# A change to a kernel

A Trainium2 kernel in raw Bass. Each change is traced through the code before it is run; then its result is given, and at the end why.

## The inputs

From the reference program:

~~~python
kernel_name = 'mk_vit_tower_cls_d1_tok_img1024_r4_1208ae'
~~~

The reference program's inputs, by name, type and shape:

~~~text
x: float32 [8, 64, 256, 4]
cls_tok: float32 [1, 1, 256]
L0_tok_Wq_w: float32 [64, 64]
L0_tok_Wq_b: float32 [64]
L0_tok_Wk_w: float32 [64, 64]
L0_tok_Wk_b: float32 [64]
L0_tok_Wv_w: float32 [64, 64]
L0_tok_Wv_b: float32 [64]
L0_tok_w_bias: float32 [256, 256]
L0_tok_out_w: float32 [256, 256]
L0_tok_out_b: float32 [256]
L0_tok_ln_g: float32 [256]
L0_tok_ln_b: float32 [256]
L0_tok_local_mask: bool [256, 256]
L0_attn_w_qkv: float32 [256, 3072]
L0_attn_reattn_w: float32 [16, 16]
L0_attn_ln_gamma: float32 [16]
L0_attn_ln_beta: float32 [16]
L0_attn_w_out: float32 [1024, 256]
L0_attn_b_out: float32 [256]
L0_ffn_w_gate: float32 [1024, 256]
L0_ffn_w_up: float32 [1024, 256]
L0_ffn_w_down: float32 [256, 1024]
~~~

## The kernel

This version passes the check below. Parts that the changes do not touch are left out, as marked.

~~~python
from contextlib import ExitStack
import concourse.bass as bass
from concourse import mybir
F32 = mybir.dt.float32
BF16 = mybir.dt.bfloat16
U8 = mybir.dt.uint8
U32 = mybir.dt.uint32
ALU = mybir.AluOpType
ACT = mybir.ActivationFunctionType
AX = mybir.AxisListType.X
P = 128
B = 8
T = 256
TT = T // P
M = 256
MC = M // P
# ... lines 17 to 19 left out
HP = H // 2
# ... lines 21 to 31 left out
NO = HP // 2
FI = 1024
# ... lines 34 to 38 left out
QMAX = 127.0
QEPS = 1e-5
# ... lines 41 to 52 left out
        self.sem, self.n = sem, len(steps)
        self.order = {s: i + 1 for i, s in enumerate(steps)}
        assert len(self.order) == self.n
    def at(self, b, step):
        return b * self.n + self.order[step]
    def before(self, b, step):
        return b * self.n + self.order[step] - 1
def is_(b, n):
    return isinstance(b, int) and b == n
def build(nc, t):
    with ExitStack() as ctx:
        def sb(name, shape, dt=F32):
            return ctx.enter_context(nc.sbuf_tensor(name, shape, dt))
        def sem(name):
            return ctx.enter_context(nc.semaphore(name))
        def stage(name, steps):
            return Stage(sem(name), steps)
# ... lines 70 to 92 left out
        w_gate = sb("w_gate", [P, MC, FI], BF16)
        w_up = sb("w_up", [P, MC, FI], BF16)
# ... lines 95 to 100 left out
        xt = sb("xt", [P, MC, T])
        xr = sb("xr", [P, TT, M])
        kv = sb("kv", [P, TT, MC, 2, P])
        th = sb("th", [P, MC, T])
# ... lines 105 to 135 left out
        sqb = sb("sqb", [P, 2, 1024])
# ... lines 137 to 154 left out
        obias = sb("obias", [P, HP])
        ot = sb("ot", [P, HP, T + 1])
        otc = sb("otc", [P, HP, B])
# ... lines 158 to 162 left out
        rs_f = sb("rs_f", [P, TT])
        xf = xn
# ... lines 165 to 172 stand in the diff
        s2 = sb("s2", [P, TT])
        s2u = sb("s2u", [P, TT])
        cd = sb("cd", [P, TT])
# ... lines 176 to 179 left out
        big = [ctx.enter_context(nc.psum_tensor(f"big{i}", [P, 1024], F32)) for i in range(3)]
        small = ctx.enter_context(nc.psum_tensor("small", [P, 1024], F32))
        bank = [big[2][:, 0:512], big[2][:, 512:1024], small[:, 0:512], small[:, 512:1024]]
        projected = [big[2], small]
        def mix_place(n):
            return big[(n + 2) % 3]
# ... lines 186 to 192 stand in the diff
        s_w3 = sem("s_w3")
        s_xt = sem("s_xt")
        s_xr = sem("s_xr")
        s_pg = [sem(f"s_pg{hf}") for hf in range(2)]
        s_sh = [[sem(f"s_sh{slot}{part}") for part in range(2)] for slot in range(2)]
# ... lines 198 to 208 stand in the diff
        setup_dve = stage("setup_dve", [
            "ones", "nh", "er", "ack", "hbq", "cst", "cag", "cve", "wb", "cn", "ct",
# ... lines 211 to 213 left out
        setup_act = stage("setup_act", ["ew", "qc"])
        setup_pe = stage("setup_pe", ["ct", "q", "k", "v", "z", "tot"])
        setup_pool = stage("setup_pool", ["crs"] + [(x, i) for i in range(3) for x in ("r", "w", "c")])
        pairs, grps, mixes = range(HP), range(NGRP), range(NMIX)
        pe_a = stage("pe_a", [("kv", 0), ("kv", 1), "q", "den", "num", "h", "xt"])
        act_a = stage("act_a", [("ek", 0), ("ek", 1), "tanh", "xt"])
        dve_a = stage("dve_a", [("kv", 0), ("kv", 1), "rd", "t", "y", "h1", ("st", 0), ("st", 1), ("ag", 0),
                                ("ag", 1), "ve", ("n", 0), ("n", 1), ("st2", 0), ("st2", 1), ("ag2", 0),
                                ("ag2", 1), "ve2", ("n2", 0), ("n2", 1)])
        pool_a = stage("pool_a", ["res", ("ekv", 0), ("ekv", 1), "rs", "g", "b", "rs2"])
        pool_h = stage("pool_h", ["hold"])
        pool_x = stage("pool_x", ["xnv"])
        pool_r = stage("pool_r", [x for n in mixes for x in [(y, n) for y in ("x", "yy", "w")]
                                  + (["qx", "qyy", "qw", "cyy", "cw"] if n == 4 else [])])
        pe_s = stage("pe_s", [("qk", 0), "class", ("s", 0), ("qk", 1)]
                     + [x for p in pairs[1:] for x in ([("qk", p + 1)] if p < HP - 1 else []) + [("s", p)]] + ["pt"])
        act_s = stage("act_s", [("q", 0)] + [x for p in pairs for x in
# ... lines 231 to 257 left out
        ff = ffn_stages("f", TT)
        fc = ffn_stages("fc", 1)
# ... lines 260 to 294 left out
        def _(sp):
            def load(b):
# ... lines 297 to 300 left out
                if not is_(b, 0):
                    sp.dma_start(xt[:], t["x_t"][b]).then_inc(s_xt, 16)
# ... lines 303 to 322 left out
            def store(b):
                for tt in range(TT):
                    sp.wait_ge(ff["dve"].sem, ff["dve"].at(b, ("o", tt)))
# ... lines 326 to 335 left out
            sp.dma_start(xt[:], t["x_t"][0]).then_inc(s_xt, 16)
# ... lines 337 to 351 left out
            sp.wait_ge(fc["dve"].sem, fc["dve"].at(0, ("o", 0)))
            sp.dma_start(out_d[:, 0, :], h3[0:B, 0, :]).then_inc(s_out, 16)
            sp.wait_ge(s_out, 16 * (B * TT + 1))
# ... lines 355 to 363 stand in the diff
                    last.then_inc(pe_a.sem, 1)
            def mixer_q(b):
                if not is_(b, 0):
                    pe.wait_ge(dve_s.sem, dve_s.at(b - 1, "pckt"))
                for c in range(MC):
                    last = mm(bank[2][:, c * T:(c + 1) * T], w_q_tok[:], xt[:, c, :], start=True, stop=True)
                last.then_inc(pe_a.sem, 1)
            def mixer_sums(b):
                pe.wait_ge(act_a.sem, act_a.at(b, ("ek", 1)))
                pe.wait_ge(dve_a.sem, dve_a.at(b, ("kv", 1)))
                if not is_(b, 0) and not is_(b, 1):
                    pe.wait_ge(act_o.sem, act_o.at(b - 2, ("o", 1, NO - 1)))
# ... lines 376 to 383 left out
            def mixer_out(b):
                pe.wait_ge(dve_a.sem, dve_a.at(b, "y"))
                pe.wait_ge(act_a.sem, act_a.at(b, "tanh"))
# ... lines 387 to 393 left out
            def mixer_turn(b):
                for tt in range(TT):
# ... lines 396 to 398 left out
                    for c in range(MC):
# ... lines 400 to 406 stand in the diff
                    pe.wait_ge(setup_dve.sem, setup_dve.at(0, "mean"))
                def class_scores():
                    if not is_(b, 0):
                        pe.wait_ge(dve_r.sem, dve_r.at(b - 1, ("a", NMIX - 3)))
                    for it in range(TT):
                        for c in range(MC):
                            mm(big[1][:, it * H:(it + 1) * H], xnt[:, c, it * P:(it + 1) * P],
                               u_q[:, c, :], start=(c == 0), stop=(c == MC - 1))
                    for c in range(MC):
                        last = mm(big[1][0:H, 64:64 + T], u_k[:, c, :], xnt[:, c, :],
                                  start=(c == 0), stop=(c == MC - 1))
                    last.then_inc(pe_s.sem, 1)
                def qk(p):
                    if p >= 2:
                        pe.wait_ge(act_s.sem, act_s.at(b, ("q", p - 2)))
                    elif p == 1:
# ... lines 423 to 432 left out
                def dots(p):
                    pe.wait_ge(act_s.sem, act_s.at(b, ("q", p)))
                    if p >= 2:
                        pe.wait_ge(act_s.sem, act_s.at(b, ("e", p - 2)))
                    elif p == 1:
                        pe.wait_ge(dve_s.sem, dve_s.at(b, "sq"))
                    elif not is_(b, 0):
                        pe.wait_ge(dve_r.sem, dve_r.at(b - 1, ("a", NMIX - 1)))
                    for it in range(TT):
                        for j in range(2):
                            last = mm(big[p % 2][:, (j * TT + it) * T:(j * TT + it + 1) * T],
# ... lines 444 to 449 left out
                if first_project:
                    first_project()
                dots(0)
                qk(1)
# ... lines 454 to 459 stand in the diff
                pe.wait_ge(dve_s.sem, dve_s.at(b, "sq"))
# ... lines 461 to 478 left out
            def mix_heads(b, n):
                it, jt, hf = group(n)
# ... lines 481 to 487 stand in the diff
                        pe.wait_ge(dve_a.sem, dve_a.at(b + 1, "y"))
                    else:
                        pe.wait_ge(act_o.sem, act_o.at(b - 1, ("o", 1, NO - 1)))
# ... lines 491 to 494 left out
                for i in range(IB // 2):
                    ib = hf * (IB // 2) + i
                    for half in ((0, 64), (64, P)):
                        j = slice(it * T + jt * P + half[0], it * T + jt * P + half[1])
                        for k_hi in range(2):
                            rows = slice(k_hi * 64, k_hi * 64 + 64)
                            last = mm(mix_place(n)[half[0]:half[1], k_hi * 512 + i * 64:k_hi * 512 + (i + 1) * 64],
                                      pg[rows, ib, j], w_rows[rows, it, ib, :], start=True, stop=True)
                last.then_inc(pe_r.sem, 1)
            def values(b, tt, hf):
                if (tt, hf) == (0, 0):
                    pe.wait_ge(pool_x.sem, pool_x.at(b, "xnv"))
                    if not is_(b, 0):
                        pe.wait_ge(ff["dve"].sem, ff["dve"].at(b - 1, ("o", 0)))
                elif (tt, hf) == (0, 1):
                    if not is_(b, 0):
                        pe.wait_ge(ff["dve"].sem, ff["dve"].at(b - 1, ("o", 1)))
# ... lines 512 to 522 left out
            def attend(b, it, g):
                cols = slice(0, P + 2) if it == 0 else mixed(it)
                n = cols.stop - cols.start
                if g == 0:
                    pe.wait_ge(dve_r.sem, dve_r.at(b, "ca" if it == 0 else ("a", NMIX - 1)))
                    if it == 0:
                        if is_(b, 0):
                            pe.wait_ge(setup_dve.sem, setup_dve.at(0, "one_col"))
                        pe.wait_ge(act_v.sem, act_v.at(b, (1, 1)))
                if it == 1 and g == 1 and not is_(b, B - 1) and not is_(b, B - 2):
                    pe.wait_ge(dve_a.sem, dve_a.at(b + 2, ("kv", 0)))
                if it == 0 and g == 1 and not is_(b, B - 1):
                    pe.wait_ge(act_a.sem, act_a.at(b + 1, "xt"))
                if g >= 2:
                    pe.wait_ge(act_o.sem, act_o.at(b, ("o", it, g - 2)))
                for q in range(2):
                    for j in range(2):
                        h = 4 * g + 2 * q + j
                        for jt in range(TT):
                            last = mm(o_bank(it, g)[j * DH:(j + 1) * DH, q * T:q * T + n],
                                      v[:, jt, h * DH:(h + 1) * DH], an[:, jt, h // 2, cols, h % 2],
                                      start=(jt == 0), stop=(jt == TT - 1))
                last.then_inc(pe_o.sem, 1)
            def project(b, it):
                pe.wait_ge(act_o.sem, act_o.at(b, ("o", it, NO - 1)))
                if it == 1 and not is_(b, B - 1):
                    pe.wait_ge(dve_s.sem, dve_s.at(b + 1, "pckt"))
                    if not is_(b, B - 2):
                        pe.wait_ge(act_a.sem, act_a.at(b + 2, "tanh"))
                dst = bank[2][:, it * M:(it + 1) * M]
                for p in range(HP):
                    mm(dst, ot[:, p, in_ot(it)], w_out[:, p, :], start=(p == 0), stop=False)
# ... lines 555 to 578 stand in the diff
                                          w[:, c, hf * 512:(hf + 1) * 512], start=(c == 0), stop=(c == MC - 1))
                        last.then_inc(st["pe"].sem, 1)
                def turn_h(tt):
                    pe.wait_ge(st["dve"].sem, st["dve"].at(b, ("r2", tt)))
                    if tt and not is_(b, B - 1):
                        pe.wait_ge(act_v.sem, act_v.at(b + 1, (0, 0)))
                    elif tt:
                        pe.wait_ge(st["dve"].sem, st["dve"].at(b, ("o", tt - 1)))
                    elif st is fc:
                        pe.wait_ge(ff["dve"].sem, ff["dve"].at(B - 1, ("o", 1)))
                    for k in range(FK):
                        last = nc.tensor.transpose(bank3_bf[:, k * P:k * P + rows], hq[0:rows, k * P:(k + 1) * P],
                                                   ident_bf[0:rows, 0:rows])
                    last.then_inc(st["pe"].sem, 1)
                def down(tt):
                    pe.wait_ge(st["act"].sem, st["act"].at(b, ("ht", tt)))
                    for k in range(FK):
                        last = mm(bank[3][0:rows, 0:M], hqt[:, k, 0:rows], w_down[:, k, :],
                                  start=(k == 0), stop=(k == FK - 1))
                    last.then_inc(st["pe"].sem, 1)
                return turn_x, gate_up, turn_h, down
# ... lines 600 to 633 left out
            def iteration(b, do_scores, do_mixer):
                mix_heads(b, 3)
                if not is_(b, 0):
                    ffn(b - 1, ff, P, TT)[-1](1)
# ... lines 638 to 645 left out
                if do_scores:
                    mixer_turn(b + 1)
                attend(b, 0, 0)
# ... lines 649 to 667 stand in the diff
                project(b, 1)
                turn_h(0)
                if do_mixer:
                    mixer_out(b + 2)
                down(0)
                turn_x(1)
                gate_up(1)
                if do_scores:
                    begin_mixing(b + 1)
                turn_h(1)
                if not do_scores:
                    down(1)
            pe.wait_ge(s_w1, 16 * len(SETUP_MIXER))
            mixer_kv(0)
# ... lines 682 to 684 left out
            mixer_out(0)
            setup_class_qk()
# ... lines 687 to 695 stand in the diff
            begin_mixing(0)
            iteration(0, True, True)
# ... lines 698 to 705 left out
            turn_x, gate_up, turn_h, down = ffn(0, fc, B, 1)
            turn_x(0)
            gate_up(0)
            turn_h(0)
            down(0)
        @block.scalar
        def _(act):
            A = nc.scalar.activation
            def mixer_tanh(b):
# ... lines 715 to 719 left out
                A(th[:], bank[2][:, :].rearrange("p (c l) -> p c l", c=MC), ACT.Tanh, bias=half_bq[:, 0:1],
                  scale=0.5).then_inc(act_a.sem, 1)
            def mixer_exp(b):
                for st in range(TT):
                    act.wait_ge(dve_a.sem, dve_a.at(b, ("kv", st)))
                    A(kv[:, st, :, 0, :], kv[:, st, :, 0, :], ACT.Exp).then_inc(act_a.sem, 1)
            def mixer_turned(b):
                act.wait_ge(pe_a.sem, pe_a.at(b, "xt"))
                if not is_(b, 0):
                    act.wait_ge(pe_s.sem, pe_s.at(b - 1, ("s", HP - 1)))
                    act.wait_ge(pool_x.sem, pool_x.at(b - 1, "xnv"))
                A(xnt[:], bank[2][:, :].rearrange("p (c l) -> p c l", c=MC), ACT.Copy).then_inc(act_a.sem, 1)
            def scores(b, before_last=None):
                def q(p):
                    act.wait_ge(pe_s.sem, pe_s.at(b, ("qk", p)))
                    A(qk_t[:, p % 2, :, :], projected[p % 2][:, :].rearrange("p (w l) -> p w l", w=2)[:, :, 0:T],
                      ACT.Copy).then_inc(act_s.sem, 1)
                q(0)
                for p in pairs:
                    g = p // 2
                    if p < HP - 1:
                        q(p + 1)
                    elif before_last:
                        before_last()
                    act.wait_ge(dve_s.sem, dve_s.at(b, ("nb", p)))
                    if not (is_(b, 0) and g < 2):
                        act.wait_ge(s_sh[g % 2][p % 2], 16 * 2 * (b * 2 + g // 2))
                    for j in range(2):
                        for it in range(TT):
                            h = 2 * p + j
                            last = A(pst[:, g % 2, h % GH, it * T:(it + 1) * T],
                                     big[p % 2][:, (j * TT + it) * T:(j * TT + it + 1) * T], ACT.Exp,
                                     bias=nb[:, h, it:it + 1], scale=SCALE, accum_out=sums[:, h, it:it + 1])
                    last.then_inc(act_s.sem, 1)
                    act.wait_ge(dve_s.sem, dve_s.at(b, ("d", p)))
                    hs = slice(2 * p, 2 * p + 2)
                    A(eck[:, hs, :], dck[:, hs, :], ACT.Exp).then_inc(act_s.sem, 1)
                act.wait_ge(dve_s.sem, dve_s.at(b, "nq"))
                if not is_(b, 0):
                    act.wait_ge(pe_r.sem, pe_r.at(b - 1, "ca"))
                A(pq[:], sqc[:], ACT.Exp, bias=nq[:, 0:1], scale=SCALE, accum_out=sumq[:, 0:1]).then_inc(act_s.sem, 1)
            def square(b, n):
# ... lines 762 to 764 left out
                if n < 2 and not is_(b, 0):
                    act.wait_ge(ff["dve"].sem, ff["dve"].at(b - 1, ("r2", n)))
                A(sqb[:, n % 2, :], mix_place(n)[:, :], ACT.Square, scale=0.5).then_inc(act_r.sem, 1)
            def root(b, n):
# ... lines 769 to 771 left out
                A(y0[:, n % 2, :], var[:, n % 2, :], ACT.Ln, bias=eps_re[:, 0:1]).then_inc(act_r.sem, 1)
                act.wait_ge(act_r.sem, act_r.at(b, ("ln", n)))
                A(y0[:, n % 2, :], y0[:, n % 2, :], ACT.Exp, scale=-0.5).then_inc(act_r.sem, 1)
            def begin_mixing(b):
# ... lines 776 to 781 left out
                A(s257, bank[2][0:H, 64:64 + T + 1], ACT.Square, scale=0.5).then_inc(act_r.sem, 1)
                square(b, 1)
            def mix(b, do_scores):
                for n in mixes[1:]:
# ... lines 786 to 792 left out
                    elif n == 3:
                        act.wait_ge(pe_r.sem, pe_r.at(b, "cv"))
                        A(cvar, bank[3][0:H, 0:T + 1], ACT.Identity, bias=eps_re[0:H, 0:1]).then_inc(act_r.sem, 1)
                        A(cln, bank[3][0:H, 0:T + 1], ACT.Ln, bias=eps_re[0:H, 0:1]).then_inc(act_r.sem, 1)
                        act.wait_ge(act_r.sem, act_r.at(b, "cln"))
                        A(cln, cln, ACT.Exp, scale=-0.5).then_inc(act_r.sem, 1)
                        act.wait_ge(dve_r.sem, dve_r.at(b, "qv"))
                        A(qln[:], qvar[:], ACT.Ln, bias=eps_re[:, 0:1]).then_inc(act_r.sem, 1)
                        act.wait_ge(act_r.sem, act_r.at(b, "qln"))
                        A(qy0[:], qln[:], ACT.Exp, scale=-0.5).then_inc(act_r.sem, 1)
# ... lines 803 to 810 left out
            def attend(b, it, g):
                act.wait_ge(pe_o.sem, pe_o.at(b, ("o", it, g)))
                if g == 0 and not is_(b, 0):
                    act.wait_ge(pool_o.sem, pool_o.at(b - 1, "oc"))
                    act.wait_ge(pe_o.sem, pe_o.at(b - 1, ("out", it)))
                if it == 0:
                    for q in range(2):
                        p = 2 * g + q
                        last = A(obias[:, p:p + 1], o_bank(it, g)[:, q * T + ONE:q * T + ONE + 1], ACT.Copy,
                                 scale=beta[:, p:p + 1])
                    last.then_inc(act_o.sem, 1)
                    act.wait_ge(act_o.sem, act_o.at(b, ("ob", g)))
                dst = slice(0, P + 1) if it == 0 else in_ot(it)
                n = dst.stop - dst.start
                for q in range(2):
                    p = 2 * g + q
                    last = A(ot[:, p, dst], o_bank(it, g)[:, q * T:q * T + n], ACT.Identity, bias=obias[:, p:p + 1],
                             scale=gamma[:, p:p + 1])
                last.then_inc(act_o.sem, 1)
            def values(b, tt, hf):
                if (tt, hf) == (0, 0) and not is_(b, 0):
                    act.wait_ge(pe_o.sem, pe_o.at(b - 1, ("o", 1, NO - 1)))
                act.wait_ge(pe_v.sem, pe_v.at(b, (tt, hf)))
# ... lines 834 to 846 stand in the diff
                if tt:
                    act.wait_ge(st["pe"].sem, st["pe"].at(b, ("dn", tt - 1)))
                A(hqt[:, :, 0:rows], bank3_bf[:, 0:FK * P].rearrange("p (k l) -> p k l", k=FK)[:, :, 0:rows],
                  ACT.Copy).then_inc(st["act"].sem, 1)
            def iteration(b, do_scores, do_mixer):
                mix(b, do_scores)
                if do_scores:
# ... lines 854 to 870 stand in the diff
            for dst, src in SETUP_ACT:
# ... lines 872 to 875 left out
            A(ew_t[:], ew_t[:], ACT.Exp).then_inc(setup_act.sem, 1)
# ... lines 877 to 879 left out
            A(v[:, 0, :], big[0][:, :], ACT.Copy).then_inc(setup_act.sem, 1)
            mixer_turned(0)
            scores(0)
# ... lines 883 to 887 left out
                iteration(b, True, True)
# ... lines 889 to 895 stand in the diff
            V = nc.vector
            def norm_stats(b, st, src, rows, tiles, stats, mv, ve, names):
                s, a, e = names
                c, r = slice(tiles[0], tiles[-1] + 1), slice(0, rows)
                for tt in tiles:
                    V.bn_stats(stats[r, tt, :], src[r, tt, :]).then_inc(st.sem, 1)
                dve.wait_ge(st.sem, st.at(b, (s, tiles[-1])))
                V.memset(ve[r, c], 0.0)
                for tt in tiles:
                    V.bn_aggr(mv[r, tt, :], stats[r, tt, :]).then_inc(st.sem, 1)
                dve.wait_ge(st.sem, st.at(b, (a, tiles[-1])))
                V.tensor_scalar(ve[r, c], mv[r, c, 1], EPS_LN, None, ALU.add).then_inc(st.sem, 1)
            def norm_apply(b, st, src, dst, rows, tiles, mv, rs, pool_st, pool_step):
                dve.wait_ge(pool_st.sem, pool_st.at(b, pool_step))
                r = slice(0, rows)
                for tt in tiles:
                    V.tensor_scalar(dst[r, tt, :], src[r, tt, :], mv[r, tt, 0:1], rs[r, tt:tt + 1],
                                    ALU.subtract, ALU.mult).then_inc(st.sem, 1)
            def mixer_in(b):
                if not is_(b, 0):
                    dve.wait_ge(pe_a.sem, pe_a.at(b - 1, "num"))
                for st in range(TT):
                    dve.wait_ge(pe_a.sem, pe_a.at(b, ("kv", st)))
                    V.tensor_tensor(kv[:, st, :, :, :].rearrange("p c a d -> p c (a d)"),
                                    bank[st][:, :].rearrange("p (c x) -> p c x", c=MC),
                                    b_kv[:, :].unsqueeze(1).to_broadcast([P, MC, 2 * P]), ALU.add)\
                        .then_inc(dve_a.sem, 1)
            def mixer_y(b):
# ... lines 924 to 929 left out
                dve.wait_ge(act_a.sem, act_a.at(b, "tanh"))
# ... lines 931 to 936 left out
            def mixer_out(b):
# ... lines 938 to 941 left out
                V.tensor_tensor(h2[:].rearrange("p t m -> p (t m)"), bank[2][:, :],
                                xr[:].rearrange("p t m -> p (t m)"), ALU.add).then_inc(dve_a.sem, 1)
                dve.wait_ge(dve_a.sem, dve_a.at(b, "h1"))
                norm_stats(b, dve_a, h2, P, range(TT), st_a, mv_a, ve_a, ("st", "ag", "ve"))
            def mixer_first_norm(b):
                norm_apply(b, dve_a, h2, h2, P, range(TT), mv_a, rs_a, pool_a, "rs")
            def mixer_stats(b):
                dve.wait_ge(pool_a.sem, pool_a.at(b, "b"))
# ... lines 950 to 956 stand in the diff
                    .then_inc(dve_s.sem, 1)
                V.tensor_copy(sqc[:, 0:T], big[1][0:H, 64:64 + T]).then_inc(dve_s.sem, 1)
# ... lines 959 to 962 left out
                if first:
                    first()
                def total(p):
                    hs = slice(2 * p, 2 * p + 2)
                    dve.wait_ge(act_s.sem, act_s.at(b, ("eck", p)))
                    V.tensor_tensor(pst[:, p // 2 % 2, 2 * (p % 2):2 * (p % 2) + 2, SUM:SUM + TT],
                                    sums[:, hs, :], eck[:, hs, :], ALU.add).then_inc(dve_s.sem, 1)
# ... lines 970 to 978 left out
                for p in pairs:
                    hs = slice(2 * p, 2 * p + 2)
                    dve.wait_ge(pe_s.sem, pe_s.at(b, ("s", p)))
                    V.reduce_max(mx[:, hs, :], big[p % 2][:, :].rearrange("p (h t l) -> p h t l", h=2, t=TT), AX)\
# ... lines 983 to 985 left out
                                           op0=ALU.mult, op1=ALU.min).then_inc(dve_s.sem, 1)
# ... lines 987 to 992 stand in the diff
                        finish_group(p // 2 - 1)
                    if p in between:
                        between[p]()
                total(HP - 1)
                finish_group(NGRP - 1)
                dve.wait_ge(act_s.sem, act_s.at(b, "eq"))
# ... lines 999 to 1013 left out
            def mix(b, do_scores):
# ... lines 1015 to 1027 left out
                for n in mixes:
# ... lines 1029 to 1037 left out
                    V.scalar_tensor_tensor(out=rstd[:, n % 2, :], in0=nww[:, n % 2, :], scalar=-3.0, in1=y0[:, n % 2, :],
                                           op0=ALU.add, op1=ALU.mult).then_inc(dve_r.sem, 1)
# ... lines 1040 to 1060 left out
            def project(b, it):
                dve.wait_ge(pe_o.sem, pe_o.at(b, ("out", it)))
                if it == 0:
                    dve.wait_ge(pool_h.sem, pool_h.at(b, "hold"))
                    if not is_(b, 0):
                        dve.wait_ge(s_out, 16 * TT * b)
                V.tensor_tensor(h3[:, it, :], bank[2][:, it * M:(it + 1) * M], hold[:, it, :], ALU.add)\
                    .then_inc(dve_o.sem, 1)
# ... lines 1069 to 1071 left out
            def ffn_norm(b, st, rows, tt):
                s, r, c = st["dve"], slice(0, rows), slice(tt, tt + 1)
                if st is ff and tt == 0 and not is_(b, B - 1):
                    dve.wait_ge(pe_a.sem, pe_a.at(b + 1, "xt"))
                norm_apply(b, s, h3, xf, rows, [tt], mv_f, rs_f, st["pool"], ("rs", tt))
                dve.wait_ge(s.sem, s.at(b, ("n", tt)))
                V.tensor_reduce(am[r, c], xf[r, tt, :], AX, ALU.max, apply_absolute_value=True).then_inc(s.sem, 1)
                dve.wait_ge(s.sem, s.at(b, ("am", tt)))
                V.tensor_scalar(am[r, c], am[r, c], QEPS, 1.0 / QMAX, ALU.max, ALU.mult).then_inc(s.sem, 1)
                dve.wait_ge(s.sem, s.at(b, ("amc", tt)))
                V.reciprocal(sx[r, c], am[r, c]).then_inc(s.sem, 1)
            def ffn_quant(b, st, rows, tt):
                s, r, c = st["dve"], slice(0, rows), slice(tt, tt + 1)
                dve.wait_ge(s.sem, s.at(b, ("sx", tt)))
                if not is_(b, 0):
                    dve.wait_ge(st["pe"].sem, st["pe"].at(b - 1, ("xt", tt)))
                V.tensor_scalar(xf[r, tt, :], xf[r, tt, :], sx[r, c], ROUND, ALU.mult, ALU.add)\
                    .then_inc(s.sem, 1)
# ... lines 1090 to 1100 stand in the diff
                ffn_quant(b, st, rows, tt)
                if after:
                    after()
            def ffn_h(b, st, rows, tt, between=None, after_hh=None, after_ah=None):
                s, r, c = st["dve"], slice(0, rows), slice(tt, tt + 1)
# ... lines 1106 to 1115 stand in the diff
                    after_hh()
                dve.wait_ge(s.sem, s.at(b, ("hh", tt)))
                V.tensor_reduce(ah[r, c], w, AX, ALU.max, apply_absolute_value=True).then_inc(s.sem, 1)
# ... lines 1119 to 1129 stand in the diff
                V.tensor_scalar(w, w, s2u[r, c], ROUND, ALU.mult, ALU.add).then_inc(s.sem, 1)
                dve.wait_ge(s.sem, s.at(b, ("r1", tt)))
                if tt:
                    dve.wait_ge(st["pe"].sem, st["pe"].at(b, ("ht", tt - 1)))
                V.tensor_scalar(hq[r, :], w, ROUND, None, ALU.subtract).then_inc(s.sem, 1)
            def ffn_out(b, st, rows, tt):
                s, r = st["dve"], slice(0, rows)
                dve.wait_ge(st["pe"].sem, st["pe"].at(b, ("dn", tt)))
                V.scalar_tensor_tensor(out=h3[r, tt, :], in0=bank[3][r, 0:M], scalar=cd[r, tt:tt + 1],
                                       in1=h3[r, tt, :], op0=ALU.mult, op1=ALU.add).then_inc(s.sem, 1)
            def iteration(b, do_scores, do_mixer):
                mix(b, do_scores)
                h3_0 = dve_o.sem, dve_o.at(b, ("h3", 0))
                if do_scores:
# ... lines 1144 to 1157 stand in the diff
                ffn_stats(b, ff, P, 1, (dve_o.sem, dve_o.at(b, ("h3", 1))))
                if do_scores:
                    row_scales(b + 1, 0)
                ffn_norm(b, ff, P, 1)
                ffn_quant(b, ff, P, 1)
                ffn_out(b, ff, P, 0)
                if do_scores:
                    row_scales(b + 1, 1)
                if do_mixer:
                    mixer_out(b + 2)
                ffn_h(b, ff, P, 1, None, (lambda: mixer_first_norm(b + 2)) if do_mixer else None,
                      (lambda: variance(b + 1, 0)) if do_scores else None)
                if not do_scores:
                    ffn_out(b, ff, P, 1)
# ... lines 1172 to 1238 left out
            then(V.tensor_tensor(v_gamma, bank[3][:, 0:HP], gamma[:], ALU.mult))
            then(V.tensor_tensor(vbt[:, :, H], bank[3][:, 0:HP], beta[:], ALU.mult))
            done("vg")
            then(V.tensor_tensor(vbt[:, :, 0:H], sel, v_gamma.unsqueeze(2).to_broadcast([P, HP, H]), ALU.mult))
            dve.wait_ge(s_w3, 16 * len(SETUP_FFN))
            for i in range(3):
                then(V.tensor_reduce(w_mean[:, i:i + 1], raw[i], mybir.AxisListType.XY, ALU.add,
# ... lines 1246 to 1248 left out
            then(V.tensor_scalar(w_mean[:], bank[3][:, M:M + 3], 1.0 / (FI * M), None, ALU.mult))
            done("mean")
# ... lines 1251 to 1258 stand in the diff
            mixer_out(1)
            mixer_first_norm(1)
# ... lines 1261 to 1268 left out
            V.tensor_tensor(h3[0:B, 0, :], bank[2][0:B, 0:M], cls_row[0:B, :], ALU.add).then_inc(dve_c.sem, 1)
            ffn_x(0, fc, B, 0, (dve_c.sem, dve_c.at(0, "h3")))
            ffn_h(0, fc, B, 0)
            ffn_out(0, fc, B, 0)
        @block.gpsimd
        def _(pool):
# ... lines 1275 to 1280 left out
            def power(b, st, src, ve, rs, rows, c, step):
                pool.wait_ge(src.sem, src.at(b, step))
                G.tensor_tensor(rs[0:rows, c], ve[0:rows, c], neg_half[0:rows, c], ALU.pow).then_inc(st.sem, 1)
            def residual(b):
# ... lines 1285 to 1287 left out
                G.tensor_tensor(xr[:], xr[:], tok_out_b[:].unsqueeze(1).to_broadcast([P, TT, M]), ALU.add)\
                    .then_inc(pool_a.sem, 1)
            def mixer_values(b):
                for st in range(TT):
                    pool.wait_ge(act_a.sem, act_a.at(b, ("ek", st)))
                    G.tensor_tensor(kv[:, st, :, 1, :], kv[:, st, :, 1, :], kv[:, st, :, 0, :], ALU.mult)\
# ... lines 1294 to 1300 stand in the diff
                pool.wait_ge(pool_a.sem, pool_a.at(b, "g"))
                G.tensor_tensor(h2[:], h2[:], tok_b[:].unsqueeze(1).to_broadcast([P, TT, M]), ALU.add)\
                    .then_inc(pool_a.sem, 1)
            def mixer_norm(b):
                power(b, pool_a, dve_a, ve_a, rs_a, P, slice(0, TT), "ve2")
            def copy_xn(b):
                pool.wait_ge(act_a.sem, act_a.at(b, "xt"))
# ... lines 1308 to 1312 left out
            def newton(b, n):
                x, w, y = nwx[:, n % 2, :], nww[:, n % 2, :], y0[:, n % 2, :]
                pool.wait_ge(dve_r.sem, dve_r.at(b, ("v", n)))
                G.tensor_tensor(x, var[:, n % 2, :], eps_re[:, 0:1].to_broadcast([P, 64]), ALU.add)\
# ... lines 1317 to 1321 left out
            def newton_class(b):
                pool.wait_ge(dve_r.sem, dve_r.at(b, "qv"))
                G.tensor_tensor(qx[:], qvar[:], eps_re[:, 0:1].to_broadcast([P, TT]), ALU.add).then_inc(pool_r.sem, 1)
# ... lines 1325 to 1351 left out
            def class_columns(b):
                pool.wait_ge(act_o.sem, act_o.at(b, ("o", 0, NO - 1)))
# ... lines 1354 to 1356 left out
                G.tensor_copy(ackc[:, bass.ds(b, 1)], ack[:, T:T + 1]).then_inc(pool_o.sem, 1)
# ... lines 1358 to 1366 stand in the diff
                if do_scores:
                    copy_xn(b + 1)
                class_columns(b)
                power(b, ff["pool"], ff["dve"], ve_f, rs_f, P, slice(0, 1), ("ve", 0))
                if do_scores:
                    class_probability(b + 1)
                if do_mixer:
                    residual(b + 2)
                    mixer_values(b + 2)
                if do_scores:
                    keep(b + 1)
                power(b, ff["pool"], ff["dve"], ve_f, rs_f, P, slice(1, 2), ("ve", 1))
                if do_scores:
                    scale_weights(b + 1)
                if do_mixer:
                    mixer_out(b + 2)
            pool.wait_ge(setup_dve.sem, setup_dve.at(0, "cve"))
            G.tensor_tensor(rs_f[:, 0:1], ve_f[:, 0:1], neg_half[:, 0:1], ALU.pow).then_inc(setup_pool.sem, 1)
# ... lines 1385 to 1391 stand in the diff
            for i, w in enumerate((w_gate, w_up, w_down)):
                G.tensor_scalar(raw[i], raw[i], w_scale[:, i:i + 1], ROUND, ALU.mult, ALU.add)\
                    .then_inc(setup_pool.sem, 1)
                pool.wait_ge(setup_pool.sem, setup_pool.at(0, ("r", i)))
                G.tensor_scalar(raw[i], raw[i], -ROUND, 1.0, ALU.add, ALU.mult).then_inc(setup_pool.sem, 1)
# ... lines 1397 to 1462 left out
~~~

## The check

Each version is built for the chip and then run in the instruction-level simulator with its race detector on. The run must end, and the outputs must be finite and agree with the reference within bounds. A version can fail by a data race, a semaphore race, a deadlock, NaN or inf, wrong values, a read of memory that it has not written, or a refusal by the build. The simulator fills memory that was never written with NaN and refuses most reads of bytes that still belong to an earlier tile.

## Change 1, to the kernel above

~~~diff
--- before.py
+++ after.py
@@ -165,8 +165,6 @@
         am = sb("am", [P, TT])
         sx = sb("sx", [P, TT])
         cg = sb("cg", [P, TT])
-        cg_half = sb("cg_half", [P, TT])
-        cgu = sb("cgu", [P, TT])
         ah = sb("ah", [P, TT])
         hm = sb("hm", [P, TT])
         cu = sb("cu", [P, TT])
@@ -186,7 +184,10 @@
         def o_bank(it, g):
             return bank[(3, 2)[g % 2] if it == 0 else (3, 0)[g % 2]]
         bank3_bf = bank[3].bitcast(BF16)
+        bank2_bf = bank[2].bitcast(BF16)
         big0_bf = big[0][:, :].bitcast(BF16)
+        def turned_x(ahead):
+            return bank2_bf[:, T * 2:T * 2 + MC * P] if ahead else big0_bf[:, 0:MC * P]
         s_w1 = sem("s_w1")
         s_w = sem("s_w")
         s_w2 = sem("s_w2")
@@ -198,11 +199,11 @@
         s_out = sem("s_out")
         def ffn_stages(tag, tiles):
             each = range(tiles)
-            x_part = ["st", "ag", "ve", "n", "am", "amc", "sx", "q1", "q2", "cg", "cgh", "cu", "cgu"]
-            h_part = ["t", "hh", "ah", "th", "s2", "s2u", "cd", "r1", "r2"]
+            x_part = ["st", "ag", "ve", "n", "am", "amc", "sx", "q1", "q2", "cg", "cu"]
+            h_part = ["hh", "ah", "th", "s2", "s2u", "cd", "r1", "r2"]
             return dict(
                 pe=stage(f"pe_{tag}", [(x, tt) for tt in each for x in ("xt", "g", "gu", "ht", "dn")]),
-                act=stage(f"act_{tag}", [(x, tt) for tt in each for x in ("xt", "tanh", "ht")]),
+                act=stage(f"act_{tag}", [(x, tt) for tt in each for x in ("xt", "silu", "ht")]),
                 dve=stage(f"dve_{tag}", [(x, 0) for x in x_part + h_part] + [(x, tt) for tt in each[1:] for x in x_part]
                           + [("o", 0)] + [(x, tt) for tt in each[1:] for x in h_part + ["o"]]),
                 pool=stage(f"pool_{tag}", [("rs", tt) for tt in each]))
@@ -355,9 +356,9 @@
         @block.tensor
         def _(pe):
             mm = nc.tensor.matmul
-            def mixer_kv(b):
+            def mixer_kv(b, tiles=range(TT)):
                 pe.wait_ge(s_xt, 16 * (b + 1))
-                for st in range(TT):
+                for st in tiles:
                     for c in range(MC):
                         last = mm(bank[st][:, c * T:(c + 1) * T], xt[:, c, st * P:(st + 1) * P], w_kv_tok[:],
                                   start=True, stop=True)
@@ -400,7 +401,7 @@
                         last = mm(bank[2][:, c * T + tt * P:c * T + (tt + 1) * P],
                                   xn[:, tt, c * P:(c + 1) * P], to_place[:], start=True, stop=True)
                 last.then_inc(pe_a.sem, 1)
-            def scores(b, first_project=None):
+            def scores(b, first_project=None, before_last=None):
                 pe.wait_ge(act_a.sem, act_a.at(b, "xt"))
                 if is_(b, 0):
                     pe.wait_ge(dve_a.sem, dve_a.at(b, "h1"))
@@ -454,6 +455,8 @@
                 for p in pairs[1:]:
                     if p < HP - 1:
                         qk(p + 1)
+                    elif before_last:
+                        before_last()
                     dots(p)
             def turn_class(b):
                 pe.wait_ge(dve_s.sem, dve_s.at(b, ("pck", NGRP - 1)))
@@ -481,7 +484,10 @@
                 if n >= 3:
                     pe.wait_ge(dve_r.sem, dve_r.at(b, ("a", n - 3)))
                 elif n and not is_(b, 0):
-                    pe.wait_ge(ff["dve"].sem, ff["dve"].at(b - 1, (("t", "hh")[n - 1], 1)))
+                    if n == 1:
+                        pe.wait_ge(ff["act"].sem, ff["act"].at(b - 1, ("silu", 1)))
+                    else:
+                        pe.wait_ge(ff["dve"].sem, ff["dve"].at(b - 1, ("hh", 1)))
                 elif n == 0:
                     pe.wait_ge(act_s.sem, act_s.at(b, ("e", HP - 1)))
                     if not is_(b, B - 1):
@@ -555,24 +561,24 @@
                 mm(dst, ack[:, it * P:(it + 1) * P], z_cls[:], start=False, stop=True).then_inc(pe_o.sem, 1)
             def ffn(b, st, rows, tiles):
                 def turn_x(tt):
+                    ahead = st is ff and tt == 0 and not is_(b, B - 1)
                     if tt:
                         pe.wait_ge(st["dve"].sem, st["dve"].at(b, ("hh", tt - 1)))
                     elif st is fc:
                         pe.wait_ge(ff["dve"].sem, ff["dve"].at(B - 1, ("hh", 1)))
-                    elif not is_(b, B - 1):
-                        pe.wait_ge(act_s.sem, act_s.at(b + 1, ("e", HP - 2)))
                     pe.wait_ge(st["dve"].sem, st["dve"].at(b, ("q2", tt)))
                     for c in range(MC):
-                        last = nc.tensor.transpose(big0_bf[:, c * P:c * P + rows],
+                        last = nc.tensor.transpose(turned_x(ahead)[:, c * P:c * P + rows],
                                                    xq[0:rows, tt, c * P:(c + 1) * P], ident_bf[0:rows, 0:rows])
                     last.then_inc(st["pe"].sem, 1)
-                def gate_up(tt):
+                def gate_up(tt, parts=(0, 1)):
                     pe.wait_ge(st["act"].sem, st["act"].at(b, ("xt", tt)))
                     if st is ff and tt == 0 and is_(b, 0):
                         pe.wait_ge(setup_pool.sem, setup_pool.at(0, ("c", 2)))
-                    for k, w in enumerate((w_gate, w_up)):
-                        if k and st is ff and tt == 0 and not is_(b, B - 1):
-                            pe.wait_ge(act_s.sem, act_s.at(b + 1, ("e", HP - 1)))
+                    for k in parts:
+                        w = (w_gate, w_up)[k]
+                        if st is ff and tt == 0 and not is_(b, B - 1):
+                            pe.wait_ge(act_s.sem, act_s.at(b + 1, ("e", HP - 2 + k)))
                         for hf in range(2):
                             for c in range(MC):
                                 last = mm(big[k][0:rows, hf * 512:(hf + 1) * 512], xqt[:, c, tt * P:tt * P + rows],
@@ -649,19 +655,22 @@
                 attend(b, 0, 1)
                 attend(b, 0, 2)
                 attend(b, 0, 3)
+                turn_x, gate_up, turn_h, down = ffn(b, ff, P, TT)
                 if do_scores:
-                    scores(b + 1, lambda: project(b, 0))
+                    scores(b + 1, lambda: project(b, 0), (lambda: mixer_kv(b + 2, [0])) if do_mixer else None)
                 else:
                     project(b, 0)
-                turn_x, gate_up, turn_h, down = ffn(b, ff, P, TT)
                 turn_x(0)
-                gate_up(0)
+                if do_mixer:
+                    mixer_kv(b + 2, [1])
+                attend(b, 1, 0)
+                gate_up(0, [0])
+                attend(b, 1, 1)
+                gate_up(0, [1])
                 if do_scores:
                     turn_class(b + 1)
-                if do_mixer:
-                    mixer_kv(b + 2)
-                for g in range(NO):
-                    attend(b, 1, g)
+                attend(b, 1, 2)
+                attend(b, 1, 3)
                 if do_mixer:
                     mixer_q(b + 2)
                     mixer_sums(b + 2)
@@ -687,9 +696,9 @@
             mixer_turn(0)
             setup_class_value()
             setup_totals()
-            scores(0)
+            scores(0, None, lambda: mixer_kv(1, [0]))
+            mixer_kv(1, [1])
             turn_class(0)
-            mixer_kv(1)
             mixer_q(1)
             mixer_sums(1)
             mixer_out(1)
@@ -834,13 +843,16 @@
                 A(v[:, tt, hf * 512:(hf + 1) * 512], bank[3][:, :], ACT.Copy).then_inc(act_v.sem, 1)
             def ffn_x(b, st, rows, tt):
                 act.wait_ge(st["pe"].sem, st["pe"].at(b, ("xt", tt)))
+                ahead = st is ff and tt == 0 and not is_(b, B - 1)
                 A(xqt[:, :, tt * P:tt * P + rows],
-                  big0_bf[:, 0:MC * P].rearrange("p (c l) -> p c l", c=MC)[:, :, 0:rows],
+                  turned_x(ahead).rearrange("p (c l) -> p c l", c=MC)[:, :, 0:rows],
                   ACT.Copy).then_inc(st["act"].sem, 1)
-            def ffn_tanh(b, st, rows, tt):
+            def ffn_silu(b, st, rows, tt):
+                if tt == 0:
+                    nc.scalar.preload_act_table_set("silu_and_others")
                 act.wait_ge(st["pe"].sem, st["pe"].at(b, ("g", tt)))
-                act.wait_ge(st["dve"].sem, st["dve"].at(b, ("cgh", tt)))
-                A(sqb[0:rows, tt, :], big[0][0:rows, :], ACT.Tanh, scale=cg_half[0:rows, tt:tt + 1])\
+                act.wait_ge(st["dve"].sem, st["dve"].at(b, ("cg", tt)))
+                A(sqb[0:rows, tt, :], big[0][0:rows, :], ACT.Silu, scale=cg[0:rows, tt:tt + 1])\
                     .then_inc(st["act"].sem, 1)
             def ffn_h(b, st, rows, tt):
                 act.wait_ge(st["pe"].sem, st["pe"].at(b, ("ht", tt)))
@@ -854,17 +866,16 @@
                     scores(b + 1, lambda: ffn_x(b, ff, P, 0))
                 else:
                     ffn_x(b, ff, P, 0)
-                ffn_tanh(b, ff, P, 0)
-                attend(b, 1, 0)
                 if do_mixer:
                     mixer_exp(b + 2)
-                for g in range(1, NO):
+                ffn_silu(b, ff, P, 0)
+                for g in range(NO):
                     attend(b, 1, g)
                 if do_mixer:
                     mixer_tanh(b + 2)
                 ffn_h(b, ff, P, 0)
                 ffn_x(b, ff, P, 1)
-                ffn_tanh(b, ff, P, 1)
+                ffn_silu(b, ff, P, 1)
                 if do_scores:
                     begin_mixing(b + 1)
                 ffn_h(b, ff, P, 1)
@@ -889,7 +900,7 @@
             iteration(B - 2, True, False)
             iteration(B - 1, False, False)
             ffn_x(0, fc, B, 0)
-            ffn_tanh(0, fc, B, 0)
+            ffn_silu(0, fc, B, 0)
             ffn_h(0, fc, B, 0)
         @block.vector
         def _(dve):
@@ -950,7 +961,7 @@
                 norm_stats(b, dve_a, h2, P, range(TT), st_a, mv_a, ve_a, ("st2", "ag2", "ve2"))
             def mixer_norm(b):
                 norm_apply(b, dve_a, h2, xn, P, range(TT), mv_a, rs_a, pool_a, "rs2")
-            def scores(b, first=None, between={}):
+            def scores(b, first=None, between={}, after_last=None):
                 dve.wait_ge(pe_s.sem, pe_s.at(b, "class"))
                 V.tensor_scalar(nsck[:].rearrange("p h t -> p t h"),
                                 big[1][:, 0:TT * H].rearrange("p (t h) -> p t h", t=TT), -SCALE, None, ALU.mult)\
@@ -987,6 +998,8 @@
                     dve.wait_ge(dve_s.sem, dve_s.at(b, ("nb", p)))
                     V.tensor_tensor(dck[:, hs, :], nb[:, hs, :], nsck[:, hs, :], ALU.subtract)\
                         .then_inc(dve_s.sem, 1)
+                    if p == HP - 1 and after_last:
+                        after_last()
                     if p:
                         total(p - 1)
                     if p and p % 2 == 0:
@@ -1090,11 +1103,7 @@
                 dve.wait_ge(s.sem, s.at(b, ("q1", tt)))
                 V.tensor_scalar(xq[r, tt, :], xf[r, tt, :], ROUND, None, ALU.subtract).then_inc(s.sem, 1)
                 V.tensor_tensor(cg[r, c], am[r, c], w_mean[r, 0:1], ALU.mult).then_inc(s.sem, 1)
-                dve.wait_ge(s.sem, s.at(b, ("cg", tt)))
-                V.tensor_scalar(cg_half[r, c], cg[r, c], 0.5, None, ALU.mult).then_inc(s.sem, 1)
                 V.tensor_tensor(cu[r, c], am[r, c], w_mean[r, 1:2], ALU.mult).then_inc(s.sem, 1)
-                dve.wait_ge(s.sem, s.at(b, ("cu", tt)))
-                V.tensor_tensor(cgu[r, c], cg_half[r, c], cu[r, c], ALU.mult).then_inc(s.sem, 1)
             def ffn_x(b, st, rows, tt, before, after=None):
                 ffn_stats(b, st, rows, tt, before)
                 ffn_norm(b, st, rows, tt)
@@ -1106,10 +1115,7 @@
                 w = sqb[r, tt, :]
                 if between:
                     between()
-                dve.wait_ge(st["act"].sem, st["act"].at(b, ("tanh", tt)))
-                V.scalar_tensor_tensor(out=w, in0=w, scalar=1.0, in1=big[0][r, :], op0=ALU.add, op1=ALU.mult)\
-                    .then_inc(s.sem, 1)
-                dve.wait_ge(s.sem, s.at(b, ("t", tt)))
+                dve.wait_ge(st["act"].sem, st["act"].at(b, ("silu", tt)))
                 dve.wait_ge(st["pe"].sem, st["pe"].at(b, ("gu", tt)))
                 V.tensor_tensor(w, big[1][r, :], w, ALU.mult).then_inc(s.sem, 1)
                 if after_hh:
@@ -1119,11 +1125,11 @@
                 if after_ah:
                     after_ah()
                 dve.wait_ge(s.sem, s.at(b, ("ah", tt)))
-                V.tensor_scalar(hm[r, c], ah[r, c], cgu[r, c], QEPS, ALU.mult, ALU.max).then_inc(s.sem, 1)
+                V.tensor_scalar(hm[r, c], ah[r, c], cu[r, c], QEPS, ALU.mult, ALU.max).then_inc(s.sem, 1)
                 dve.wait_ge(s.sem, s.at(b, ("th", tt)))
                 V.reciprocal(s2[r, c], hm[r, c]).then_inc(s.sem, 1)
                 dve.wait_ge(s.sem, s.at(b, ("s2", tt)))
-                V.tensor_scalar(s2u[r, c], s2[r, c], QMAX, cgu[r, c], ALU.mult, ALU.mult).then_inc(s.sem, 1)
+                V.tensor_scalar(s2u[r, c], s2[r, c], QMAX, cu[r, c], ALU.mult, ALU.mult).then_inc(s.sem, 1)
                 V.tensor_scalar(cd[r, c], hm[r, c], 1.0 / QMAX, w_mean[r, 2:3], ALU.mult, ALU.mult)\
                     .then_inc(s.sem, 1)
                 dve.wait_ge(s.sem, s.at(b, ("s2u", tt)))
@@ -1144,14 +1150,12 @@
                     def first():
                         project(b, 0)
                         ffn_stats(b, ff, P, 0, h3_0)
-                    scores(b + 1, first, {0: lambda: ffn_norm(b, ff, P, 0), 1: lambda: ffn_quant(b, ff, P, 0)})
+                    scores(b + 1, first, {0: lambda: ffn_norm(b, ff, P, 0), 1: lambda: ffn_quant(b, ff, P, 0)},
+                           (lambda: mixer_in(b + 2)) if do_mixer else None)
                 else:
                     project(b, 0)
                     ffn_x(b, ff, P, 0, h3_0)
-                if do_mixer:
-                    ffn_h(b, ff, P, 0, lambda: mixer_in(b + 2))
-                else:
-                    ffn_h(b, ff, P, 0)
+                ffn_h(b, ff, P, 0)
                 if do_mixer:
                     mixer_y(b + 2)
                 project(b, 1)
@@ -1251,8 +1255,7 @@
             then(V.tensor_scalar(w_mean[:], w_mean[:], QEPS, None, ALU.max))
             done("meanc")
             then(V.reciprocal(w_scale, w_mean[:]))
-            scores(0)
-            mixer_in(1)
+            scores(0, None, {}, lambda: mixer_in(1))
             mixer_y(1)
             row_scales(0, 0)
             row_scales(0, 1)
@@ -1294,7 +1297,6 @@
                         .then_inc(pool_a.sem, 1)
             def mixer_out(b):
                 power(b, pool_a, dve_a, ve_a, rs_a, P, slice(0, TT), "ve")
-            def mixer_affine(b):
                 pool.wait_ge(dve_a.sem, dve_a.at(b, ("n", 1)))
                 G.tensor_tensor(h2[:], h2[:], tok_g[:].unsqueeze(1).to_broadcast([P, TT, M]), ALU.mult)\
                     .then_inc(pool_a.sem, 1)
@@ -1358,9 +1360,7 @@
             def iteration(b, do_scores, do_mixer):
                 for n in mixes:
                     newton(b, n)
-                    if n == 0 and do_scores:
-                        mixer_affine(b + 1)
-                    elif n == 3 and do_scores:
+                    if n == 3 and do_scores:
                         mixer_norm(b + 1)
                     elif n == 4:
                         newton_class(b)
@@ -1385,7 +1385,6 @@
             residual(0)
             mixer_values(0)
             mixer_out(0)
-            mixer_affine(0)
             mixer_norm(0)
             keep(0)
             pool.wait_ge(setup_dve.sem, setup_dve.at(0, "wsc"))
~~~

### Trace

1. The diff, in order.
- SBUF: `cg_half` and `cgu` go.
- PSUM: `bank2_bf` and `turned_x(ahead)` are added. Turned x goes to bf16 columns 512:768 of `bank[2]` when ahead, else to `big[0]`.
- Stages: x_part loses `cgh`, `cgu`; h_part loses `t`; act `tanh` becomes `silu`.
- PE: `mixer_kv` takes tiles; `scores` gets `before_last`; `mix_heads` waits on `silu` for n=1; `turn_x` drops its wait on `e`; `gate_up` takes parts, each with its `e` wait; iteration and setup are reordered.
- ACT: Silu with a table preload; `mixer_exp` moves before the FFN activation.
- DVE: `after_last` runs `mixer_in` inside `scores`; two scale steps and the add-multiply step are removed.
- Pool: `mixer_affine` is folded into `mixer_out`.

2. Stage counts. DVE emits `st ag ve n am amc sx q1 q2 cg cu`, the new x_part. `ffn_h` emits `hh, ah, th, s2, s2u, cd, r1, r2`, the new h_part. For two tiles the list is x0, h0, x1, o0, h1, o1. The iteration issues `ffn_quant(…,1)`, `ffn_out(…,0)`, `ffn_h(…,1)`, `ffn_out(…,1)`, with the last deferred when scores follow. ACT emits xt, silu, ht per tile. The counts match.

3. Arithmetic. Before, (tanh(cg·g/2)+1)·g·u was scaled by `cgu` = cg·cu/2. Now `sqb` = silu(cg·g), `w` = u·`sqb`, scaled by `cu`. Silu(y) = y(1+tanh(y/2))/2, so the values agree. `hm` = max(ah·cu, QEPS), and `s2u` = QMAX·cu/hm. Does DVE read `cu` before it has landed? The read follows the wait on `("ah", tt)`, a count above that of `cu`, so it is complete. ACT reads `cg` after its own wait on `("cg", tt)`. `cg` is a [P,1] scale pointer, legal for ACTIVATE.

4. Silu itself. The Trainium skill (ScalarE: Activation LUTs) lists Silu among the functions and says a function missing from the active set gives wrong results, normally prevented by an automatic load. The preload call comes before tile 0 only. Between tiles come Identity, Tanh and Copy. Whether Tanh shares a set named `silu_and_others`, and the behaviour of the preload helper, are not shown. This stays a small risk.

5. Does `turn_x(0)` overwrite live data in `bank[2]`? It covers fp32 columns 256:384. With HP=8, qk(7) used `small[:,0:256]` and `small[:,512:768]`. `dots(7)` waits `("q", 7)`, so ACT has finished that read. `attend(b,0,3)` used columns 256:386, and `project(b,0)` waited for `("o", 0, NO-1)`. DVE read `project(b,0)` from columns 0:256 before the stats that lead to `q2`, which `turn_x` waits for. No reader of the bank remains, so neither a collision nor a cleared accumulation arises.

6. Who overwrites turned x? ACT reads it in `ffn_x`; `gate_up(0,[0])` waits act `("xt",0)`. `turn_class`, `mixer_q` and `project(b,1)` all follow on PE. For b=B-1, `ahead` is false on both PE and ACT, so both use `big[0]`. Tile 1 also uses `big[0]`, after `("hh",0)`, which itself waited for `silu` 0 to read it. This closes.

7. `gate_up(0,[0])` writes `big[0]`, last used by dots(6). Its wait is `("e", HP-2+0)`=e6. Part 1 writes `big[1]` and waits e7. Each exp reader, and the DVE max before it through `nb`, is covered.

8. `mixer_kv(b+2,[0])` runs after qk(7) and before dots(7), writing `bank[0]`, low `big[2]`. qk(6) lived in `big[2]`; dots(6), already issued, waited `("q",6)`. Tile 1 writes `bank[1]`, free for the same reason. The `pe_a` increments stay kv0, kv1, q, with `xt` of b+1 earlier.

9. Cycle check at p=7. ACT sits in `ffn_x(b,0)` until PE issues `turn_x(0)`. PE needs dots(7) (q7, e5, both earlier on ACT) and `q2`, which DVE made at p=1. DVE takes the max of s7, writes nb7 and dck, then waits for kv1. PE issues kv1 right after `turn_x(0)` with only the `s_xt` wait. ACT then does exp 7 and eck 7, then DVE does total(7). No printed wait closes a loop.

10. One hidden dependency: `mixer_kv` waits `s_xt` ≥ 16(b+3), now before `("pck", NGRP-1)` exists. If SP issued that load behind the last group's moves of b+1, this would lock. The lines holding SP's order are left out, so this cannot be decided.

11. Attend reorder. `attend(b,1,0)` writes `bank[3]`, where q7 has been copied. `attend(b,1,1)` writes `bank[0]` and waits `dve_a` kv0 of b+2; DVE reaches it inside scores. `attend(b,1,2)` waits ACT `("o",1,0)`; ACT gets there after `mixer_exp` (DVE kv) and `ffn_silu(0)`, whose `("g",0)` PE has issued. At b=B-2 the kv wait is skipped, and `bank[0]` held q6, already copied. At b=B-1 there are no scores and `project(b,0)` ordered the ACT reads.

12. `turn_class(b+1)` waits for the last pack. DVE needs eck 7 for it, and ACT needs nothing later from PE. DVE reaches `ffn_h(b,0)` after scores; silu and gu come from instructions before `turn_class`. This closes.

13. `kv` reuse: `mixer_in(b+2)` waits `pe_a` num of b+1. ACT exp waits DVE kv, and Pool multiplies after ek. Setup matches: DVE `mixer_in(1)` in scores(0), PE kv(1) split around dots(7).

14. `mix_heads(…,1)` writes `big[0]`. Its last reader is now silu(1), the new wait. n=2 writes `big[1]`, read by hh(1), which is awaited. `sqb` reuse by `square` keeps its r2 wait.

15. Pool. `mixer_out(b+2)` now waits `("n",1)` of b+2 at the end of iteration b. DVE emits it in the hh callback of `ffn_h(b,1)`, needing only `rs` from Pool, issued just before, and silu/gu of tile 1. No newton of b+1 is needed first. Order rs, g, b, rs2 is kept, and b=1 gets its affine through its own `mixer_out`, whose call is in left-out lines.

16. Weighing: no fault is found in printed lines. The riskiest new access is the transpose into `bank[2]`, closed by `pe.wait_ge(act_s.sem, act_s.at(b, ("q", p)))` in dots(7) and the `("q2", tt)` wait. The residual risks are SP's load order (deadlock) and the Silu preload. The forecast is a pass.

Verdict before the run: it passes the check (chance of passing: 78 in 100).

### Result

The version passed the check. It also gave the right result on a Trainium2 chip.

## Why change 1 passed

A near version failed with a data race:

~~~text
PsumBankConflict: PSUM bank conflict (core 0): Activation READ(small) and the earlier PE WRITE(small) both use PSUM bank 6, partitions 0-31, and nothing orders them: the earlier instruction is PE instruction #529 and engine Activation is only synchronized with PE instructions through #523.
Prior Instruction I-1034 :  PE Matmult out=[dt.bfloat16@small_set+640:[[2048, 128], [1, 128]]] in=[dt.bfloat16@ident_bf_set:[[128, 128], [1, 128]], dt.bfloat16@xq_set+128:[[512, 128], [1, 128]]] start_tensor_calc=True stop_tensor_calc=True is_transpose=True tile_size=(128, 128) tile_position=(0, 0)  update:S[pe_f]++1
[cut]
~~~

From that version to this one:

~~~diff
--- before.py
+++ after.py
@@ -657,15 +657,11 @@
                 attend(b, 0, 3)
                 turn_x, gate_up, turn_h, down = ffn(b, ff, P, TT)
-                def before_last():
-                    turn_x(0)
-                    if do_mixer:
-                        mixer_kv(b + 2, [0])
                 if do_scores:
-                    scores(b + 1, lambda: project(b, 0), before_last)
-                    if do_mixer:
-                        mixer_kv(b + 2, [1])
+                    scores(b + 1, lambda: project(b, 0), (lambda: mixer_kv(b + 2, [0])) if do_mixer else None)
                 else:
                     project(b, 0)
-                    turn_x(0)
+                turn_x(0)
+                if do_mixer:
+                    mixer_kv(b + 2, [1])
                 attend(b, 1, 0)
                 gate_up(0, [0])
~~~

The version passed the simulator and gave the right result on a chip. The riskiest access is `turn_x(0)` writing `turned_x(ahead)`, bf16 columns 512:768 (fp32 256:384) of `bank[2]`, because that bank also holds half of `projected[1]`, which is `small`. ACT's `q(7)` copy reads columns 0:256 of both halves of `small`. The bytes are disjoint, but the bank is shared. By the Trainium skill (PSUM), two engines on one bank and quadrant collide even at disjoint columns; the message calls this a bank conflict.

Here `turn_x(0)` follows the whole of `scores`, so PE has already passed `pe.wait_ge(act_s.sem, act_s.at(b, ("q", p)))` in `dots(7)`, and the copy is finished.

The near version put `turn_x(0)` in `before_last`, between `qk(7)` and `dots(7)`. The message names PE #529, an `is_transpose=True` write at `small_set+640` from `xq_set+128`. That is `turned_x` with c=1, 512+128. It conflicts with an Activation read of `small` synchronized only through #523. The message does not name the reader further, but the `q(7)` copy is the ACT read of `small` that `dots(7)` awaits, and moving `turn_x(0)` behind that wait removes the fault. The `q2` wait orders DVE's quantised input, not this ACT read.

`mixer_kv(b + 2, [0])` may stay before `dots(7)`: it writes `bank[0]`, in `big[2]`, whose `q(6)` read `dots(6)` already awaited.

The trace in hindsight. The forecast was right. Step 5 decided it: it named `dots(7)` waiting on `("q", 7)` before the transpose into `bank[2]`, and step 16 ranked that access as the riskiest. Step 4 left the Silu table set open and step 10 left SP's load order undecided on omitted lines. The passing run settles the second for this version: no deadlock; for the first, the chip gave the right values. Step 15 also relied on a left-out Pool call for b=1.

To carry over. When a PE write moves into a PSUM bank shared with an ACT source, check that a wait covering that ACT read precedes it in PE's order, even where the columns are disjoint; a wait on the new write's own input need not order that read, though it does where the input's producer is that ACT read or had itself waited for it.
